# A change to a kernel

A Trainium2 kernel in raw Bass. Each change is traced through the code before it is run; then its result is given, and at the end why.

## The inputs

From the reference program:

~~~python
kernel_name = 'mk_decoder_postln_d1_seqx_r4_a7d312'
~~~

The reference program's inputs, by name, type and shape:

~~~text
x: float32 [16, 128, 256]
ctx_1024: float32 [16, 128, 256]
L0_attn_A: float32 [64, 64]
L0_attn_Bw: float32 [64, 256]
L0_attn_Bb: float32 [64]
L0_attn_Cw: float32 [256, 64]
L0_attn_Cb: float32 [256]
L0_attn_Dw: float32 [256, 256]
L0_attn_Db: float32 [256]
L0_attn_W_ih: float32 [384, 256]
L0_attn_b_ih: float32 [384]
L0_attn_W_hh: float32 [384, 128]
L0_attn_b_hh: float32 [384]
L0_attn_proj_w: float32 [256, 128]
L0_attn_proj_b: float32 [256]
L0_attn_gate_w: float32 [2, 256]
L0_attn_gate_b: float32 [2]
L0_xattn_Wq: float32 [256, 256]
L0_xattn_Wk: float32 [256, 256]
L0_xattn_Wv: float32 [256, 256]
L0_ffn_gate_w: float32 [256, 8]
L0_ffn_gate_b: float32 [8]
L0_ffn_w1: float32 [8, 256, 1024]
L0_ffn_b1: float32 [8, 1024]
L0_ffn_w2: float32 [8, 1024, 256]
L0_ffn_b2: float32 [8, 256]
~~~

## The kernel

This version passes the check below. Parts that the changes do not touch are left out, as marked.

~~~python
from contextlib import ExitStack
import concourse.bass as bass
from concourse import mybir
F32 = mybir.dt.float32
U32 = mybir.dt.uint32
F16 = mybir.dt.float16
BF16 = mybir.dt.bfloat16
ALU = mybir.AluOpType
ACT = mybir.ActivationFunctionType
AX = mybir.AxisListType
B, N, D = 16, 128, 256
SSM, RNN = 64, 128
FF, E = 1024, 8
S = B * N
CAP = int(1.25 * S / E)
CT = -(-CAP // 128)
P = 128
ST = P // B
TILES = S // P
CH = 2 * ST
CHUNKS = N // CH
HD = D // P
# ... lines 23 to 26 left out
W_TOP = 2.0 ** 7
TINY = 1e-24
# ... lines 29 to 38 stand in the diff
_at = 0
for _name, _w in (("ident", P), ("cosq", N), ("sinq", N), ("cosk", N), ("sink", N), ("mask", N),
# ... lines 41 to 45 left out
def mk_decoder_kernel(nc, xtok, xT, ctxT, consts, AbE, BwT, CwE, DwT, W_ihT, b_rows, bsel, iota, W_hhT, projT,
                      gateT, gate_b, WqT, WkT, WvT, rgwT, rgb, w1, b1, w2, b2, out):
    x2_d = nc.dram_tensor("x2_d", (S, D), F32, kind="Internal").ap()
    ybuf = nc.dram_tensor("ybuf", (2 * S, D), F32, kind="Internal").ap()
    with ExitStack() as ctx:
        def sb(name, shape, dt=F32):
            return ctx.enter_context(nc.sbuf_tensor(name, shape, dt))
# ... lines 53 to 69 left out
        pw = sb("pw", [RNN, D])
        bz = sb("bz", [3 * 32, RNN + D])
        bzp = sb("bzp", [3 * 32, RNN + D], BF16)
        bzq = sb("bzq", [3 * 32, RNN + D], BF16)
        bst = sb("bst", [3 * 32, 512], F16)
        iota16 = sb("iota16", [P, P + E * CT], F16)
        ones16 = sb("ones16", [3 * 32, P], F16)
        gw = sb("gw", [P, HD, 2])
        gb = sb("gb", [P, 2])
        wq = sb("wq", [P, HD, D])
# ... lines 80 to 90 left out
        xfin_t = [sb(f"xfin_t{j}", [P, HD, P]) for j in range(2)]
        xres = [sb(f"xres{j}", [P, D]) for j in range(2)]
        hist = [sb(f"hist{j}", [RNN, ST * 2 * B]) for j in range(2)]
# ... lines 94 to 121 left out
        cq = sb("cq", [P, 2 * N])
        gxs = sb("gxs", [P, 2])
        s1a = sb("s1a", [P, D])
        s1b = sb("s1b", [P, D])
        st1 = sb("st1", [P, 6])
# ... lines 127 to 132 stand in the diff
        tm = sb("tm", [P, 4, 2 * P])
        wsq = tm[:, 0:HD, :]
        qr = sb("qr", [P, HD, 2 * P])
        qp = [sb(f"qp{i}", [P, HD, 2 * P], F16) for i in range(2)]
        ret = sb("ret", [P, B, CH])
        rp = [sb(f"rp{i}", [P, B, CH], F16) for i in range(2)]
# ... lines 139 to 141 left out
        mv2 = sb("mv2", [P, 2, 2])
        ve2 = sb("ve2", [P, 2])
        rs2 = sb("rs2", [P, 2])
        x2 = sb("x2", [P, TILES, D])
# ... lines 146 to 200 left out
        zero = sb("zero", [P, D])
# ... lines 202 to 207 left out
        bank = [ctx.enter_context(nc.psum_tensor(f"bank{i}", [P, 512], F32)) for i in range(8)]
        RZ = bank[0:2]
        NS = bank[2:4]
        FB = bank[4]
        QB = bank[5]
        TB = bank[6]
        SC = bank[7]
        NW = 2 * ST * B
        names = ("w_hh w_k w_v w_rec w_fin w_att w_late w_in w_sel pz_ready c_load ctx_load0 ctx_load1 ctx_load2 ctx_load3 xin0 xin1 xfin0 xfin1 xres0 xres1 "
# ... lines 217 to 225 stand in the diff
        def ev(ap):
            return ap.rearrange("p (c two) -> p c two", two=2)[:, :, 0]
        def od(ap):
            return ap.rearrange("p (c two) -> p c two", two=2)[:, :, 1]
        def k_products(i):
            return ktm if i % 2 == 0 else x2[:].rearrange("p k d -> p (k d)")[:, 0:2048].rearrange("p (a b) -> p a b", a=4)
# ... lines 232 to 241 left out
        def halves(bk):
            return bk[:, 0:2 * (P + E)].rearrange("p (h c) -> p h c", h=2)[:, :, 0:P]
# ... lines 244 to 249 left out
        def _(sp):
# ... lines 251 to 318 left out
            for r in range(3):
                sp.wait_ge(q[f"ost{r}"], 16 * len(range(r, CHUNKS, 3)))
        @block.gpsimd
        def _(pool):
            def rot_k(i):
                pool.wait_ge(q["k_mul"], 4 * (i + 1))
                t = k_products(i)
                pool.tensor_tensor(kT[:, 0, bass.ts(i, 512)], t[:, 0, :], t[:, 1, :], ALU.subtract).then_inc(q["k_rot"], 1)
                pool.tensor_tensor(kT[:, 1, bass.ts(i, 512)], t[:, 2, :], t[:, 3, :], ALU.add).then_inc(q["k_rot"], 1)
            def rstd(var, eps, out_, ready, done, scratch, n):
                pool.wait_ge(var, n)
                pool.tensor_tensor(scratch[0], scratch[1], epst[:, 0:scratch[0].shape[-1]], ALU.add).then_inc(eps, 1)
                pool.wait_ge(eps, n)
# ... lines 332 to 368 stand in the diff
            pool.wait_ge(q["init_v"], INIT_V)
# ... lines 370 to 385 stand in the diff
                w = slice(j * TILES, (j + 1) * TILES)
                pool.wait_ge(q["hi1_ready"], j + 1)
                pool.tensor_tensor(hit[:, w, :], hi1[:, w, :], con("tok").unsqueeze(2).to_broadcast([P, TILES, E * CT]),
# ... lines 389 to 393 left out
            pool.wait_ge(q["x2_st"], 16 * CHUNKS)
# ... lines 395 to 428 left out
            def rstd_3(c):
                pool.wait_ge(q["var3"], c + 1)
                pool.tensor_tensor(ng3[:, c, :], zero[:, 0:2], mv3[:, c, :, 0], ALU.subtract).then_inc(q["neg3"], 1)
                pool.tensor_tensor(ve3[:], mv3[:, c, :, 1], epst[:, 0:2], ALU.add).then_inc(q["eps3"], 1)
# ... lines 433 to 443 left out
        def _(act):
            def rec(g, j, s):
                t = CH * g + ST * j + s
                act.wait_ge(q["rz_ready"], t + 1)
                nc.scalar.activation(od(rzb[:]), RZ[j][:, s * 2 * B:(s + 1) * 2 * B], ACT.Sigmoid).then_inc(q["r_ready"], 1)
# ... lines 449 to 471 stand in the diff
            def w_square(i):
                if i == 0:
# ... lines 474 to 479 left out
                nc.scalar.activation(wsq, (wq, wk, wv)[i][:], ACT.Square, accum_out=sq[:, i:i + 1]).then_inc(q["wsqs"], 1)
            def v_out(b):
                act.wait_ge(q["v_mm"], b + 1)
                nc.scalar.copy(vt[:, b, :], v_bank(b)[:, 0:D]).then_inc(q["v_copy"], 1)
# ... lines 484 to 490 left out
            def high(piece):
                i = int(piece[1:])
                if piece[0] == "k":
                    act.wait_ge(q["k_rot"], i + 1)
                    dst, src, k = kp[0][:, i % 2, bass.ts(i // 2, 512)], kT[:, i % 2, bass.ts(i // 2, 512)], 1
                else:
# ... lines 497 to 517 stand in the diff
                        if 2 <= s < 10:
                            c_square(2 * s - 4)
# ... lines 520 to 526 stand in the diff
                        if s == 1:
                            act.wait_ge(q["scl_done"], 1)
                        for n, piece in enumerate(PIECES):
                            if HI_STEP[n] == s:
                                high(piece)
            act.dma_start(wih[:], W_ihT.rearrange("(h p) r -> p h r", p=P)).then_inc(q["w_in"], 16)
            act.dma_start(whh[:], W_hhT).then_inc(q["w_hh"], 16)
            act.dma_start(bst[:], bsel).then_inc(q["w_sel"], 16)
# ... lines 535 to 547 stand in the diff
                        act.wait_ge(q[f"w{p // 2 + 1}l{j}"], 16 * i + 16)
                    src = quarter(w1t[j], w2t[j], p)
                    if p > 1 or not (isinstance(e, int) and e == 0):
# ... lines 551 to 556 left out
            def w_high(e, j, p):
                if p == 0:
                    act.wait_ge(q["wscl_ready"], 4 * e + 1)
                nc.scalar.activation(quarter(w1p[j][0], w2p[j][0], p), quarter(w1t[j], w2t[j], p), ACT.Copy,
                                     scale=wscl[j][:, p // 2:p // 2 + 1]).then_inc(q["w_hi"], 1)
            def exponentials(part, a, b):
# ... lines 563 to 569 stand in the diff
            squares(0, 0, 0)
            exponentials(1, TILES - 4, TILES)
            squares(1, 1, 0)
            def rows_high(e, j):
                act.wait_ge(q["xtr_ready"], e + 1)
                for h in range(HD):
                    nc.scalar.copy(xp[j][0][:, h, :], bank[h][:, 0:CAP]).then_inc(q["xhi_ready"], 1)
            def hidden(e, j, f):
# ... lines 578 to 582 left out
                nc.scalar.activation(h32[:, f % 4, :], bank[2 + f % 4][:, 0:CAP], ACT.Relu,
                                     bias=b1s[j][:, f:f + 1]).then_inc(q["h32_ready"], 1)
            def expert(i, j):
# ... lines 586 to 599 left out
                for h in range(HD):
                    nc.scalar.activation(yT[:, h, :], bank[6 + h][:, 0:CAP], ACT.Identity, scale=wund[j][:],
                                         bias=b2t[:, bass.ds(e * HD + h, 1)]).then_inc(q["yT_ready"], 1)
# ... lines 603 to 610 left out
            def weighted(c):
                act.wait_ge(q[f"yl{c}"], 32)
                nc.scalar.activation(yg[c][:, 0, :], yg[c][:, 0, :], ACT.Copy, scale=wt[:, 0, 2 * c:2 * c + 1]).then_inc(q["c_w"], 1)
            weighted(0)
            weighted(1)
            for c in range(CHUNKS):
# ... lines 617 to 621 left out
                for i in range(2):
                    last = nc.scalar.activation(ot[c % 3][:, i, :], cb[(2 * c + i) % 4], ACT.Identity,
                                                bias=nm3[:, c, i:i + 1], scale=rs3[:, c, i:i + 1])
                last.then_inc(q["o_ready"], 1)
        @block.tensor
        def _(pe):
            def mm(out_, lhsT, rhs, start=True, stop=True):
# ... lines 629 to 634 stand in the diff
                mm(RZ[j][:, 0:NW], bzq[:, 0:RNN], bst[:, 0:NW], start, False)
                return mm(NS[j][:, 0:NW], bzq[:, 0:RNN], bst[:, NW:2 * NW], start, False)
            def in_half(j, h):
                for i in range(3):
                    if i < 2:
                        o = RZ[j][:, 0:NW].rearrange("p (s i b) -> p i s b", i=2, b=B)[:, i]
# ... lines 641 to 644 left out
            def in_b(j):
                in_half(j, 1).then_inc(q["in_done"], 1)
            def rec(g, j, s, first=False):
# ... lines 648 to 656 left out
                if first:
# ... lines 658 to 660 left out
                    mm(RZ[j][:, 3 * P:3 * P + 16], ones16[:], no[:, 0:16], False, False).then_inc(q["rz_ready"], 1)
                    mm(NS[j][:, NW:NW + 16], ones16[:], no[:, 0:16], False, False).then_inc(q["ns_ready"], 1)
# ... lines 663 to 669 left out
                pe.wait_ge(q["h2_done"], t + 1)
# ... lines 671 to 673 left out
            def fin_a(n, j):
                pe.wait_ge(q[f"xfin{j}"], 16 * ((n - j) // 2 + 1) if isinstance(n, int) else 8 * n + (16 - 8 * j))
                if not isinstance(n, int) or n >= 1:
# ... lines 677 to 689 stand in the diff
                    for h in range(HD):
                        last = mm(TB[:, h * 256 + j * P:h * 256 + (j + 1) * P], x1[j][:, h * P:(h + 1) * P], con("perm"))
                last.then_inc(q["x1tr_ready"], 1)
            def q_proj(c, o):
# ... lines 694 to 702 stand in the diff
                    pe.wait_ge(q["x2_ready"], 2 * c + 1)
                if part == 0:
                    pe.wait_ge(q["ql_ready"], 2 * c + 2)
                for b in range(part * B // 2, (part + 1) * B // 2):
                    for i, (x, y, h) in enumerate((x, y, h) for x, y in PAIRS for h in range(HD)):
                        last = mm(bk[:].rearrange("p (c x) -> p c x", c=2)[:, :, b * CH:(b + 1) * CH], kp[x][:, h, b * N:(b + 1) * N],
                                  twice(of_batch(qp[y][:, h, :], b)), i == 0, i == 5)
                if part == 1:
                    last.then_inc(q["sc_ready"], 1)
            def mix(c, part, drain=False):
                bk = (NS[1], RZ[1]) if drain else (QB, SC)
                if part == 0:
                    pe.wait_ge(q["rl_ready"], c + 1)
                for b in range(part * B // 2, (part + 1) * B // 2):
                    for h in range(HD):
                        for i, (x, y) in enumerate(PAIRS):
                            last = mm(bk[h][:].rearrange("p (c j b t) -> p c j b t", c=2, j=2, b=B)[:, :, :, b, :],
                                      vp[x][:, b, h * P:(h + 1) * P], twice(rp[y][:, b, :]), i == 0, i == 2)
                if part == 1:
                    last.then_inc(q["pv_ready"], 1)
            def back(c):
                pe.wait_ge(q["res_ready"], 2 * c + 2)
                for j, bk in enumerate((QB, SC)):
                    for h in range(HD):
                        last = mm(bk[:, h * P:h * P + P + E], sT[:, h, j * P:(j + 1) * P], rgi[:, h, :], h == 0, h == 1)
                last.then_inc(q["back_ready"], 1)
# ... lines 729 to 736 left out
            def v_mm(b):
# ... lines 738 to 741 left out
                elif b > 0:
                    pe.wait_ge(q["v_copy"], b if b < V_EARLY else b - 1)
                for h in range(HD):
                    last = mm(v_bank(b)[:, 0:D], ctxb[:, h, b * N:(b + 1) * N], wv[:, h, :], h == 0, h == 1)
                last.then_inc(q["v_mm"], 1)
            def sums():
# ... lines 748 to 761 stand in the diff
                        pe.wait_ge(q["wsplit"], 2)
# ... lines 763 to 802 stand in the diff
                            pe.wait_ge(q["w_k"], 16)
                        if s == 1:
# ... lines 805 to 807 left out
                        if s in V_FIRST:
# ... lines 809 to 815 stand in the diff
                        if s == 15:
                            pe.wait_ge(q["kv_lo"], 16)
            no = zero[:].bitcast(F16)[0:3 * 32, :]
            pe.wait_ge(q["pz_ready"], 2)
            for i in range(PE_WARM):
                mm(SC[:], ones16[:], no)
# ... lines 822 to 826 left out
            in_b(0)
            pe.wait_ge(q["bsplit"], 4)
            pe.wait_ge(q["w_sel"], 32)
# ... lines 830 to 849 stand in the diff
            q_proj(c, 1)
            mix(c - 1, 1)
            scores(c, 0, True)
            scores(c, 1, True)
            back(c - 1)
            mix(c, 0, True)
            mix(c, 1, True)
            pe.wait_ge(q["x2_ready"], 2 * c + 1)
            back(c)
            pe.wait_ge(q["rt"], RT_CUM)
# ... lines 860 to 862 left out
            last.then_inc(q["rmm"], 1)
            def norms(e, j, bk=1):
                pe.wait_ge(q["wsq_ready"], 5 * e + 5)
                mm(bank[bk][:, 384:390], ones[:], wsum2[j][:].rearrange("p w k -> p (w k)")).then_inc(q["wnsum"], 1)
# ... lines 867 to 946 left out
        def _(dve):
            def rec(g, j, s):
# ... lines 949 to 952 left out
                nc.vector.tensor_tensor_scan(ub[:], rzb[:, 0:2 * B], NS[j][:, s * 32:s * 32 + 32], 0.0,
                                             ALU.mult, ALU.add).then_inc(q["npre_ready"], 1)
                nc.vector.tensor_scalar(ev(mb[:]), od(rzb[:, 2 * B:4 * B]), hneg[:, 0:1], hup[:, 0:1], ALU.mult, ALU.add)
                nc.vector.tensor_tensor(od(mb[:]), od(rzb[:, 2 * B:4 * B]), h_of(pj, ps), ALU.mult).then_inc(q["zh_ready"], 1)
# ... lines 957 to 961 left out
                nc.vector.tensor_tensor_scan(h1[:], nb[:], mb[:], 0.0, ALU.mult, ALU.add).then_inc(q["h1_done"], 1)
                nc.vector.tensor_tensor_scan(hist[j][:, s * 32:(s + 1) * 32], nb[:], mb[:], 0.0, ALU.mult, ALU.add).then_inc(q["hist_done"], 1)
                dve.wait_ge(q["hist_done"], t + 1)
                nc.vector.tensor_tensor(h2[:], h_of(j, s), od(h1[:]), ALU.subtract).then_inc(q["h2_done"], 1)
# ... lines 966 to 975 stand in the diff
                nc.vector.bn_stats(st1[:], s1b[:]).then_inc(q["stat1"], 1)
                dve.wait_ge(q["init_v"], INIT_V)
                dve.wait_ge(q["stat1"], n + 1)
                nc.vector.bn_aggr(mv1[:], st1[:]).then_inc(q["var1"], 1)
# ... lines 980 to 992 stand in the diff
                    nc.vector.tensor_tensor(qp[1][:, h, :], qr[:, h, :], qp[0][:, h, :], ALU.subtract).then_inc(q["ql_ready"], 1)
            def ret_low(c):
                dve.wait_ge(q["rh_ready"], c + 1)
                nc.vector.tensor_tensor(rp[1][:], ret[:], rp[0][:], ALU.subtract).then_inc(q["rl_ready"], 1)
            def decay(c, bk=SC):
                dve.wait_ge(q["sc_ready"], c + 1)
                m = con("mask")[:, bass.ts(c, CH)].unsqueeze(1).to_broadcast([P, B, CH])
                nc.vector.tensor_tensor(ret[:], bk[:, 0:B * CH].rearrange("p (b t) -> p b t", t=CH), m,
                                        ALU.mult).then_inc(q["ret_ready"], 1)
            def residual(c, h, bk=(QB, SC)):
                if h == 0:
                    dve.wait_ge(q["x1R_ready"], c + 1)
                    dve.wait_ge(q["pv_ready"], c + 1)
                nc.vector.scalar_tensor_tensor(sT[:, h, :], bk[h][:, 0:256], und[:, 2:3], x1R[:, h, :],
                                               ALU.mult, ALU.add).then_inc(q["res_ready"], 1)
            def stats_2(c):
                dve.wait_ge(q["back_ready"], c + 1)
                for i, bk in enumerate((QB, SC)):
                    for h in range(HD):
                        last = nc.vector.bn_stats(st2[:, i, h, :], halves(bk)[:, h, :])
                last.then_inc(q["stat2"], 1)
            def var_2(c):
                dve.wait_ge(q["init_v"], INIT_V)
                dve.wait_ge(q["stat2"], c + 1)
                for i in range(2):
                    last = nc.vector.bn_aggr(mv2[:, i, :], st2[:, i, :, :])
                last.then_inc(q["var2"], 1)
            def logits(c, j):
                if j == 0:
                    dve.wait_ge(q["rstd2"], c + 1)
                bk = (QB, SC)[j]
                nc.vector.scalar_tensor_tensor(lg[:, bass.ds(2 * c + j, 1), :].rearrange("p o e -> p (o e)"), bk[:, P:P + E], rs2[:, j:j + 1],
                                               rgbt[:], ALU.mult, ALU.add).then_inc(q["lg_ready"], 1)
            def norm_2(c, j):
                bk = (QB, SC)[j]
                nc.vector.tensor_scalar(x2[:, bass.ds(2 * c + j, 1), :].rearrange("p o (h d) -> p (o h) d", h=HD), halves(bk), mv2[:, j, 0:1],
                                        rs2[:, j:j + 1], ALU.subtract, ALU.mult).then_inc(q["x2_ready"], 1)
# ... lines 1030 to 1050 left out
                nc.vector.tensor_scalar(nrm[:], nrm[:], TINY, None, ALU.max).then_inc(q["nrm_done"], 1)
# ... lines 1052 to 1055 left out
            def tables():
                dve.wait_ge(q["scl_done"], 1)
                nc.vector.tensor_scalar(cq[:], cst[:, CC["cosq"][0]:CC["sinq"][1]], scl[:, 0:1], None, ALU.mult).then_inc(q["scl_done"], 1)
# ... lines 1059 to 1063 left out
            def low(n):
                i = int(PIECES[n][1:])
                dve.wait_ge(q["kv_hi"], n + 1)
                if PIECES[n][0] == "k":
                    w = bass.ts(i // 2, 512)
                    dst, src, first, k = kp[1][:, i % 2, w], kT[:, i % 2, w], kp[0][:, i % 2, w], 1
                else:
# ... lines 1071 to 1077 stand in the diff
                        if s == 0:
# ... lines 1079 to 1110 stand in the diff
                        if s == 10:
                            dve.wait_ge(q["w_fin"], 16 * 5)
# ... lines 1113 to 1124 stand in the diff
                                low(n)
            nc.vector.memset(ones16[:], 1.0).then_inc(q["pz_ready"], 1)
            nc.vector.memset(zero[:], 0.0).then_inc(q["pz_ready"], 1)
            nc.vector.memset(rzb[:], 0.0).then_inc(q["init_v"], 1)
            nc.vector.memset(nb[:], 0.0).then_inc(q["init_v"], 1)
            nc.vector.memset(hist[1][:], 0.0).then_inc(q["init_v"], 1)
# ... lines 1131 to 1138 left out
            nc.vector.tensor_tensor(bzr, bz[:], bzp[:], ALU.subtract).then_inc(q["bsplit"], 1)
            nc.vector.tensor_copy(bzq[0:32, :], bzp[0:32, :])
            dve.wait_ge(q["bsplit"], 2)
            nc.vector.tensor_copy(bzq[64:96, :], bzr[64:96, :]).then_inc(q["bsplit"], 1)
            nc.vector.tensor_copy(bzq[32:64, :], bzr[32:64, :])
            dve.wait_ge(q["bsplit"], 3)
            nc.vector.tensor_tensor(bzq[64:96, :], bzr[64:96, :], bzq[64:96, :], ALU.subtract).then_inc(q["bsplit"], 1)
# ... lines 1146 to 1155 left out
            nc.vector.scalar_tensor_tensor(whp[1][:], whh[:], hdown[:, 0:1], whp[0][:], ALU.mult, ALU.subtract).then_inc(q["wsplit"], 1)
            dve.wait_ge(q["init_p"], INIT_P)
            nc.vector.memset(h1[:], 0.0).then_inc(q["h1_done"], 1)
# ... lines 1159 to 1168 stand in the diff
            fuse(n, 1, 0)
            fuse(n, 1, 1)
# ... lines 1171 to 1176 stand in the diff
                ins.then_inc(q["rt"], 1)
                dve.wait_ge(q["rt"], step[0])
            def soften(a, b, part):
                def bk(ap):
                    return ap.unsqueeze(2).to_broadcast([P, b - a, E])
                t = slice(a, b)
                dve.wait_ge(q["lg_ready"], b)
# ... lines 1184 to 1186 left out
                dve.wait_ge(q["ract"], part + 1)
# ... lines 1188 to 1360 left out
def _constants():
# ... lines 1362 to 1372 left out
    scale = base[None, :].astype(np.float64) ** (pos[:, None] / 512.0)
# ... lines 1374 to 1446 left out
~~~

## The check

Each version is built for the chip and then run in the instruction-level simulator with its race detector on. The run must end, and the outputs must be finite and agree with the reference within bounds. A version can fail by a data race, a semaphore race, a deadlock, NaN or inf, wrong values, a read of memory that it has not written, or a refusal by the build. The simulator fills memory that was never written with NaN and refuses most reads of bytes that still belong to an earlier tile.

## Change 1, to the kernel above

~~~diff
--- before.py
+++ after.py
@@ -29,10 +29,10 @@
 PAIRS = ((0, 0), (1, 0), (0, 1))
 V_FIRST = (1, 3, 9, 11)
 V_EARLY = len(V_FIRST)
-V_SLOTS = (2, 4, 6, 7, 9, 11)
+V_SLOTS = (2, 4, 6, 7, 10, 11)
 PIECES = ("k0", "k1", "k2", "k3", "k4", "k5", "v0", "v1", "k6", "v2", "k7", "v3", "v4", "v5", "v6", "v7")
 HI_STEP = (1, 1, 2, 2, 3, 3, 4, 5, 5, 6, 8, 8, 9, 10, 12, 13)
-LO_STEP = (2, 3, 4, 5, 6, 6, 7, 7, 8, 8, 9, 9, 10, 13, 13, 14)
+LO_STEP = (2, 3, 4, 5, 6, 6, 7, 7, 8, 8, 11, 11, 11, 13, 13, 14)
 RET_DOWN = 2.0 ** -8
 PE_WARM = 6
 CC = {}
@@ -127,6 +127,10 @@
         mv1 = sb("mv1", [P, 2])
         ve1 = sb("ve1", [P, 1])
         rs1 = sb("rs1", [P, 1])
+        ng1 = sb("ng1", [P, 1])
+        nm1 = sb("nm1", [P, 1])
+        ng2 = sb("ng2", [P, 2])
+        nm2 = sb("nm2", [P, 2])
         x1 = [sb(f"x1_{j}", [P, D]) for j in range(2)]
         x1T = sb("x1T", [P, HD, 2 * P])
         x1R = sb("x1R", [P, HD, 2 * P])
@@ -217,9 +221,9 @@
                  "init_v init_p hscale wsplit pw_ready bsplit k_mm k_mul k_rot v_mm v_copy wsqs csqs nsum cguard nrm_done inv_done scl_done gcent "
                  "kv_hi kv_lo "
                  "in_done rz_ready ns_ready r_ready sg_ready npre_ready n_ready zh_ready h1_done hist_done h2_done hs_done "
-                 "fin_ready gx_ready fuse_a fuse_b stat1 var1 eps1 rstd1 x1_ready x1tr_ready x1T_ready x1R_ready "
+                 "gate_ready fin_ready gx_ready fuse_a fuse_b stat1 var1 eps1 neg1 pow1 rstd1 shift1 x1_ready x1tr_ready x1T_ready x1R_ready "
                  "q_ready qmul_ready qr_ready qh_ready ql_ready sc_ready ret_ready rh_ready rl_ready pv_ready res_ready back_ready "
-                 "stat2 var2 eps2 rstd2 lg_ready x2_ready rt ract rmm "
+                 "stat2 var2 eps2 neg2 rstd2 shift2 lg_ready x2_ready rt ract rmm "
                  "zrow x2_st hi_ready hi1_ready hit_ready ws_ready ix_ready imm imm_read gix_ready xe0 xe1 w1l0 w1l1 w2l0 w2l1 xtr_ready xhi_ready xlo_ready h_mm h32_ready h_hi h_lo y_mm wsq_ready wnsum wnrm_ready winv_ready wscl_ready w_hi w_lo yT_ready ytr_ready yt_ready yst0 yst1 "
                  "yl0 yl1 yl2 yl3 yl4 yl5 yl6 yl7 c_w c_even c_odd c_b stat3 var3 eps3 neg3 pow3 rstd3 o_ready ost0 ost1 ost2")
         q = {n: sem(n) for n in names.split()}
@@ -332,37 +336,52 @@
                 pool.tensor_tensor(out_, scratch[0], mhalf[:, 0:scratch[0].shape[-1]], ALU.pow).then_inc(done, 1)
             def rstd_1(n):
                 rstd(q["var1"], q["eps1"], rs1[:], None, q["rstd1"], (ve1[:], mv1[:, 1:2]), n + 1)
-            def rot_q(c):
-                for h, op in enumerate((ALU.subtract, ALU.add)):
-                    pool.wait_ge(q["qmul_ready"], 2 * c + h + 1)
-                    pool.tensor_tensor(qr[:, h, :], tm[:, 2 * h, :], tm[:, 2 * h + 1, :], op).then_inc(q["qr_ready"], 1)
-            def q_low(c):
-                for h in range(HD):
-                    pool.wait_ge(q["qh_ready"], 2 * c + h + 1)
-                    pool.tensor_tensor(qp[1][:, h, :], qr[:, h, :], qp[0][:, h, :], ALU.subtract).then_inc(q["ql_ready"], 1)
-            def ret_low(c):
-                pool.wait_ge(q["rh_ready"], c + 1)
-                pool.tensor_tensor(rp[1][:], ret[:], rp[0][:], ALU.subtract).then_inc(q["rl_ready"], 1)
+            def rot_q(c, h):
+                pool.wait_ge(q["qmul_ready"], 2 * c + 2)
+                op = (ALU.subtract, ALU.add)[h]
+                pool.tensor_tensor(qr[:, h, :], tm[:, 2 * h, :], tm[:, 2 * h + 1, :], op).then_inc(q["qr_ready"], 1)
+            def q_low(c, h):
+                pool.wait_ge(q["qh_ready"], 2 * c + h + 1)
+                pool.tensor_tensor(qp[1][:, h, :], qr[:, h, :], qp[0][:, h, :], ALU.subtract).then_inc(q["ql_ready"], 1)
             def rstd_2(c):
                 rstd(q["var2"], q["eps2"], rs2[:], None, q["rstd2"], (ve2[:], mv2[:, :, 1]), c + 1)
-            def iteration(g, A, M):
-                if A:
-                    rstd_1(2 * g - 2)
-                    if not M:
-                        rot_k(3)
-                    rstd_1(2 * g - 1)
-                if A and not M:
-                    for i in range(8):
-                        pool.dma_start(ybuf[i * 4 * P:(i + 1) * 4 * P, :].rearrange("(k p) d -> p k d", p=P),
-                                       zero[:].unsqueeze(1).to_broadcast([P, 4, D])).then_inc(q["zrow"], 16)
-                if M:
-                    ret_low(g - 2)
-                if A:
-                    rot_q(g - 1)
-                if M:
-                    rstd_2(g - 2)
-                if A:
-                    q_low(g - 1)
+            def shift_1(g):
+                pool.tensor_tensor(ng1[:], zero[:, 0:1], mv1[:, 0:1], ALU.subtract).then_inc(q["neg1"], 1)
+                pool.wait_ge(q["neg1"], g - 1)
+                pool.wait_ge(q["rstd1"], 2 * g - 1)
+                pool.tensor_tensor(nm1[:], ng1[:], rs1[:], ALU.mult).then_inc(q["shift1"], 1)
+            def shift_2(c):
+                pool.tensor_tensor(ng2[:], zero[:, 0:2], mv2[:, :, 0], ALU.subtract).then_inc(q["neg2"], 1)
+                pool.wait_ge(q["neg2"], c + 1)
+                pool.wait_ge(q["rstd2"], c + 1)
+                pool.tensor_tensor(nm2[:], ng2[:], rs2[:], ALU.mult).then_inc(q["shift2"], 1)
+            def behind(g, s):
+                pool.wait_ge(q["h2_done"], CH * g + s + 2)
+            def iteration(g):
+                rstd_1(2 * g - 2)
+                shift_1(g)
+                rstd_1(2 * g - 1)
+                behind(g, 11)
+                rot_q(g - 1, 0)
+                behind(g, 12)
+                rot_q(g - 1, 1)
+                behind(g, 13)
+                q_low(g - 1, 0)
+                rstd_2(g - 2)
+                shift_2(g - 2)
+                behind(g, 14)
+                q_low(g - 1, 1)
+            def second():
+                rstd_1(0)
+                rot_k(3)
+                rstd_1(1)
+                for i in range(8):
+                    pool.dma_start(ybuf[i * 4 * P:(i + 1) * 4 * P, :].rearrange("(k p) d -> p k d", p=P),
+                                   zero[:].unsqueeze(1).to_broadcast([P, 4, D])).then_inc(q["zrow"], 16)
+                for h in range(HD):
+                    rot_q(0, h)
+                for h in range(HD):
+                    q_low(0, h)
             pool.memset(ones[:], 1.0).then_inc(q["init_p"], 1)
             pool.memset(mhalf[:], -0.5).then_inc(q["init_p"], 1)
             pool.memset(epst[:], EPS).then_inc(q["init_p"], 1)
@@ -370,16 +389,15 @@
             pool.wait_ge(q["init_p"], INIT_P)
             for i in range(3):
                 rot_k(i)
-            iteration(0, False, False)
             pool.wait_ge(q["nrm_done"], 1)
             pool.tensor_tensor(inv[:], nrm[:], mhalf[:], ALU.pow).then_inc(q["inv_done"], 1)
-            iteration(1, True, False)
+            second()
             with pool.Fori(2, CHUNKS) as g:
-                iteration(g, True, True)
+                iteration(g)
             rstd_1(TILES - 2)
             rstd_1(TILES - 1)
-            ret_low(CHUNKS - 2)
-            rot_q(CHUNKS - 1)
+            for h in range(HD):
+                rot_q(CHUNKS - 1, h)
             rstd_2(CHUNKS - 2)
             rstd_2(CHUNKS - 1)
             for j in range(2):
@@ -449,23 +467,30 @@
                 nc.scalar.activation(sgb[:], RZ[j][0:SSM, NW + s * B:NW + (s + 1) * B], ACT.Sigmoid).then_inc(q["sg_ready"], 1)
                 act.wait_ge(q["npre_ready"], t + 1)
                 nc.scalar.activation(od(nb[:]), od(ub[:]), ACT.Tanh).then_inc(q["n_ready"], 1)
-            def gates(n):
-                act.wait_ge(q["fin_ready"], n + 1)
+            def gates(n, j):
+                act.wait_ge(q["gate_ready"], n + 1)
                 for i in range(2):
-                    nc.scalar.activation(gxs[:, i:i + 1], TB[:, i:i + 1], ACT.Sigmoid, bias=gb[:, i:i + 1]).then_inc(q["gx_ready"], 1)
-            def x1T_copy(c):
+                    nc.scalar.activation(gxs[:, i:i + 1], RZ[j][:, 3 * P + i:3 * P + i + 1], ACT.Sigmoid, bias=gb[:, i:i + 1]).then_inc(q["gx_ready"], 1)
+            def x1T_copy(c, h):
                 act.wait_ge(q["x1tr_ready"], c + 1)
-                for h in range(HD):
-                    nc.scalar.copy(x1T[:, h, :], TB[:, h * 256:(h + 1) * 256]).then_inc(q["x1T_ready"], 1)
+                nc.scalar.copy(x1T[:, h, :], TB[:, h * 256:(h + 1) * 256]).then_inc(q["x1T_ready"], 1)
             def x1R_copy(c, first=False):
                 act.wait_ge(q["x1T_ready"], 2 * c + 2)
                 if not first:
                     act.wait_ge(q["res_ready"], 2 * c)
                 nc.scalar.copy(x1R[:], x1T[:]).then_inc(q["x1R_ready"], 1)
-            def q_high(c):
-                for h in range(HD):
-                    act.wait_ge(q["qr_ready"], 2 * c + h + 1)
-                    nc.scalar.copy(qp[0][:, h, :], qr[:, h, :]).then_inc(q["qh_ready"], 1)
+            def q_high(c, h):
+                act.wait_ge(q["qr_ready"], 2 * c + h + 1)
+                nc.scalar.copy(qp[0][:, h, :], qr[:, h, :]).then_inc(q["qh_ready"], 1)
+            def norm_1(g):
+                act.wait_ge(q["shift1"], g - 1)
+                nc.scalar.activation(x1[0][:], s1b[:], ACT.Identity, bias=nm1[:], scale=rs1[:]).then_inc(q["x1_ready"], 1)
+            def norm_2(c, j):
+                if j == 0:
+                    act.wait_ge(q["shift2"], c + 1)
+                    act.wait_ge(q["lg_ready"], 2 * c + 2)
+                nc.scalar.activation(x2[:, bass.ds(2 * c + j, 1), :].rearrange("p o (h d) -> p (o h) d", h=HD), halves((QB, SC)[j]), ACT.Identity,
+                                     bias=nm2[:, j:j + 1], scale=rs2[:, j:j + 1]).then_inc(q["x2_ready"], 1)
             def ret_high(c):
                 act.wait_ge(q["ret_ready"], c + 1)
                 nc.scalar.copy(rp[0][:], ret[:]).then_inc(q["rh_ready"], 1)
@@ -497,21 +522,43 @@
                     act.wait_ge(q["v_copy"], 2 * i + 2)
                     dst, src, k = vp[0][:, 2 * i:2 * i + 2, :], vt[:, 2 * i:2 * i + 2, :], 2
                 nc.scalar.activation(dst, src, ACT.Copy, scale=scl[:, k:k + 1]).then_inc(q["kv_hi"], 1)
-            def iteration(g, A, M):
+            def iteration(g):
+                for s in range(CH):
+                    rec(g, s // ST, s % ST)
+                    if s == 1:
+                        gates(2 * g - 1, 1)
+                    if s == 2:
+                        norm_1(g)
+                    if s == 6:
+                        ret_high(g - 2)
+                        x1T_copy(g - 1, 0)
+                    if s == 7:
+                        x1T_copy(g - 1, 1)
+                    if s == 12:
+                        x1R_copy(g - 1)
+                    if s == 13:
+                        q_high(g - 1, 0)
+                        gates(2 * g, 0)
+                    if s == 14:
+                        q_high(g - 1, 1)
+                    if s == 15:
+                        norm_2(g - 2, 0)
+                        norm_2(g - 2, 1)
+            def early(g, A):
                 for s in range(CH):
                     rec(g, s // ST, s % ST)
                     if A and s == 1:
-                        gates(2 * g - 1)
-                    if M and s == 6:
-                        ret_high(g - 2)
+                        gates(2 * g - 1, 1)
                     if A and s == 7:
-                        x1T_copy(g - 1)
+                        x1T_copy(g - 1, 0)
+                        x1T_copy(g - 1, 1)
                     if A and s == 11:
-                        x1R_copy(g - 1, not M)
+                        x1R_copy(g - 1, True)
                     if s == 13:
-                        gates(2 * g)
+                        gates(2 * g, 0)
                     if A and s == 14:
-                        q_high(g - 1)
+                        q_high(g - 1, 0)
+                        q_high(g - 1, 1)
                     if not A:
                         if s in V_FIRST:
                             v_out(V_FIRST.index(s))
@@ -520,7 +567,7 @@
                             c_square(2 * s - 3)
                         if 10 <= s < 13:
                             w_square(s - 10)
-                    elif not M:
+                    else:
                         if s in V_SLOTS:
                             for b in range(2):
                                 v_out(V_EARLY + 2 * V_SLOTS.index(s) + b)
@@ -535,13 +582,14 @@
             act.wait_ge(q["init_v"], INIT_V)
             act.wait_ge(q["init_p"], INIT_P)
             nc.scalar.activation(warm[:], epst[:, 0:1], ACT.Sigmoid)
-            iteration(0, False, False)
-            iteration(1, True, False)
+            early(0, False)
+            early(1, True)
             with act.Fori(2, CHUNKS) as g:
-                iteration(g, True, True)
-            gates(TILES - 1)
+                iteration(g)
+            gates(TILES - 1, 1)
             ret_high(CHUNKS - 2)
-            x1T_copy(CHUNKS - 1)
+            x1T_copy(CHUNKS - 1, 0)
+            x1T_copy(CHUNKS - 1, 1)
             def squares(e, j, i):
                 for p in range(4):
                     if p % 2 == 0:
@@ -563,7 +611,8 @@
                 act.wait_ge(q["rt"], RT_EXP[part])
                 nc.scalar.activation(pe_[:, a:b, :], pe_[:, a:b, :], ACT.Exp).then_inc(q["ract"], 1)
             exponentials(0, 0, TILES - 4)
-            q_high(CHUNKS - 1)
+            q_high(CHUNKS - 1, 0)
+            q_high(CHUNKS - 1, 1)
             x1R_copy(CHUNKS - 1)
             ret_high(CHUNKS - 1)
             act.wait_ge(q["w_late"], 80)
@@ -629,6 +678,8 @@
                 return nc.tensor.matmul(out_, lhsT, rhs, start=start, stop=stop, skip_group_check=True)
             def in_a(n, j):
                 pe.wait_ge(q[f"xin{j}"], 16 * ((n - j) // 2 + 1) if isinstance(n, int) else 8 * n + (16 - 8 * j))
+                if not isinstance(n, int) or n >= 2:
+                    pe.wait_ge(q["gx_ready"], 2 * n - 2)
                 in_bias(j)
                 in_half(j, 0)
             def in_bias(j, start=True):
@@ -677,13 +728,13 @@
                     pe.wait_ge(q["fuse_b"], n)
                 mm(FB[:, 0:D], hsb[j][:], cwe[:], True, False)
                 mm(FB[:, 0:D], xfin_t[j][:, 0, :], dw[:, 0, :], False, False)
-                mm(FB[:, D:2 * D], ones16[:], bzq[:, RNN:RNN + D], False, False)
+                for h in range(HD):
+                    last = mm(RZ[j][:, 3 * P:3 * P + 2], xfin_t[j][:, h, :], gw[:, h, :], h == 0, h == 1)
+                last.then_inc(q["gate_ready"], 1)
             def fin_b(n, j):
                 mm(FB[:, 0:D], xfin_t[j][:, 1, :], dw[:, 1, :], False, True)
-                mm(FB[:, D:2 * D], od(hist[j][:]), pw[:], False, True)
-                for h in range(HD):
-                    last = mm(TB[:, 0:2], xfin_t[j][:, h, :], gw[:, h, :], h == 0, h == 1)
-                last.then_inc(q["fin_ready"], 1)
+                mm(FB[:, D:2 * D], ones16[:], bzq[:, RNN:RNN + D], False, False)
+                mm(FB[:, D:2 * D], od(hist[j][:]), pw[:], False, True).then_inc(q["fin_ready"], 1)
             def x1_tr(c):
                 pe.wait_ge(q["x1_ready"], 2 * c + 2)
                 for j in range(2):
@@ -694,9 +745,8 @@
                 if o == 0:
                     pe.wait_ge(q["x1T_ready"], 2 * c + 2)
                 for h in range(HD):
-                    last = mm(TB[:, o * 256:(o + 1) * 256], wq[:, h, o * P:(o + 1) * P], x1T[:, h, :], h == 0, h == 1)
-                if o == 1:
-                    last.then_inc(q["q_ready"], 1)
+                    last = mm((TB, FB)[o][:, 0:256], wq[:, h, o * P:(o + 1) * P], x1T[:, h, :], h == 0, h == 1)
+                last.then_inc(q["q_ready"], 1)
             def scores(c, part, drain=False):
                 bk = NS[0] if drain else SC
                 if part == 0 and not drain:
@@ -748,14 +798,44 @@
                 pe.wait_ge(q["wsqs"], 3)
                 pe.wait_ge(q["csqs"], HD * B)
                 pe.wait_ge(q["w_late"], 80)
-                pe.wait_ge(q["gx_ready"], 2)
+                pe.wait_ge(q["v_copy"], V_EARLY)
                 mm(TB[:, 64:67], ones[:], sq[:, 0:3])
                 for h in range(HD):
                     mm(TB[:, 96:96 + B], ones[:], sq[:, 3 + h * B:3 + (h + 1) * B], h == 0, h == 1)
                 for h in range(HD):
                     last = mm(TB[:, 72:72 + E], ones[:], rgw[:, h, :], h == 0, h == 1)
                 last.then_inc(q["nsum"], 1)
-            def iteration(g, A, M, has_next):
+            def iteration(g, has_next):
+                for s in range(CH):
+                    rec(g, s // ST, s % ST)
+                    if s == 0:
+                        fin_a(2 * g - 1, 1)
+                    if s == 1:
+                        fin_b(2 * g - 1, 1)
+                    if s in (2, 3):
+                        scores(g - 2, s - 2)
+                    if s == 4:
+                        in_a(2 * g + 1, 1)
+                    if s == 5:
+                        x1_tr(g - 1)
+                    if s == 6:
+                        in_b(1)
+                    if s in (7, 10):
+                        mix(g - 2, (s - 7) // 3)
+                    if s in (8, 9):
+                        q_proj(g - 1, s - 8)
+                    if s == 11:
+                        pe.wait_ge(q["qmul_ready"], 2 * g)
+                        fin_a(2 * g, 0)
+                    if s == 12:
+                        back(g - 2)
+                    if s == 13:
+                        fin_b(2 * g, 0)
+                    if has_next and s == 14:
+                        in_a(2 * g + 2, 0)
+                    if has_next and s == 15:
+                        in_b(0)
+            def early(g, A):
                 for s in range(CH):
                     rec(g, s // ST, s % ST, not A and s == 0)
                     if not A and s == 0:
@@ -763,40 +843,29 @@
                     if A and s == 0:
                         fin_a(2 * g - 1, 1)
                     if A and s == 1:
-                        pe.wait_ge(q["gx_ready"], 4 * g - 2)
-                        if not M:
-                            pe.wait_ge(q["gcent"], 1)
-                            pe.wait_ge(q["nrm_done"], 1)
+                        pe.wait_ge(q["gcent"], 1)
+                        pe.wait_ge(q["nrm_done"], 1)
                         fin_b(2 * g - 1, 1)
-                    if M and s in (2, 4):
-                        scores(g - 2, (s - 2) // 2)
                     if s == 3:
                         in_a(2 * g + 1, 1)
                     if s == 5:
                         in_b(1)
                     if A and s == 6:
-                        pe.wait_ge(q["gx_ready"], 4 * g)
                         x1_tr(g - 1)
-                    if M and s in (7, 9):
-                        mix(g - 2, (s - 7) // 2)
-                    if A and s in (8, 10):
-                        q_proj(g - 1, (s - 8) // 2)
-                    if M and s == 11:
-                        back(g - 2)
+                    if A and s in (8, 9):
+                        q_proj(g - 1, s - 8)
                     if s == 12:
                         if not A:
                             pe.wait_ge(q["w_fin"], 16 * 5)
                             pe.wait_ge(q["pw_ready"], 1)
+                        else:
+                            pe.wait_ge(q["qmul_ready"], 2 * g)
                         fin_a(2 * g, 0)
                     if s == 13:
-                        if A:
-                            pe.wait_ge(q["qmul_ready"], 2 * g)
-                        else:
-                            pe.wait_ge(q["v_copy"], V_EARLY)
                         fin_b(2 * g, 0)
-                    if has_next and s == 14:
+                    if s == 14:
                         in_a(2 * g + 2, 0)
-                    if has_next and s == 15:
+                    if s == 15:
                         in_b(0)
                     if not A:
                         if s == 0:
@@ -809,7 +878,7 @@
                             v_mm(V_FIRST.index(s))
                         if s == 15:
                             sums()
-                    elif not M:
+                    else:
                         if s in V_SLOTS:
                             for b in range(2):
                                 v_mm(V_EARLY + 2 * V_SLOTS.index(s) + b)
@@ -830,20 +899,19 @@
             pe.wait_ge(q["init_v"], INIT_V)
             pe.wait_ge(q["init_p"], INIT_P)
             in_bias(0, False)
-            iteration(0, False, False, True)
-            iteration(1, True, False, True)
+            early(0, False)
+            early(1, True)
             with pe.Fori(2, CHUNKS - 1) as g:
-                iteration(g, True, True, True)
-            iteration(CHUNKS - 1, True, True, False)
+                iteration(g, True)
+            iteration(CHUNKS - 1, False)
             c = CHUNKS - 1
             pe.wait_ge(q["hs_done"], N + 1)
             pe.wait_ge(q["h2_done"], N + 1)
             fin_a(TILES - 1, 1)
-            pe.wait_ge(q["gx_ready"], 2 * TILES - 2)
             fin_b(TILES - 1, 1)
             scores(c - 1, 0)
             scores(c - 1, 1)
-            pe.wait_ge(q["gx_ready"], 2 * TILES)
+            pe.wait_ge(q["qmul_ready"], 2 * c)
             x1_tr(c)
             mix(c - 1, 0)
             q_proj(c, 0)
@@ -966,10 +1034,13 @@
             def fuse(n, j, part):
                 if part == 0:
                     dve.wait_ge(q["gx_ready"], 2 * n + 2)
+                    dve.wait_ge(q["fin_ready"], n + 1)
                     dve.wait_ge(q[f"xres{j}"], 16 * ((n - j) // 2 + 1) if isinstance(n, int) else 8 * n + (16 - 8 * j))
                     nc.vector.scalar_tensor_tensor(s1a[:], FB[:, 0:D], gxs[:, 0:1], xres[j][:], ALU.mult, ALU.add).then_inc(q["fuse_a"], 1)
                 else:
                     dve.wait_ge(q["fuse_a"], n + 1)
+                    if not isinstance(n, int):
+                        dve.wait_ge(q["x1_ready"], n)
                     nc.vector.scalar_tensor_tensor(s1b[:], FB[:, D:2 * D], gxs[:, 1:2], s1a[:], ALU.mult, ALU.add).then_inc(q["fuse_b"], 1)
             def stats_1(n):
                 dve.wait_ge(q["fuse_b"], n + 1)
@@ -980,13 +1051,17 @@
             def norm_1(n, j):
                 dve.wait_ge(q["rstd1"], n + 1)
                 nc.vector.tensor_scalar(x1[j][:], s1b[:], mv1[:, 0:1], rs1[:], ALU.subtract, ALU.mult).then_inc(q["x1_ready"], 1)
-            def rotate(c, h):
-                dve.wait_ge(q["q_ready"], c + 1)
-                for i, (half, w) in enumerate(((0, 0), (1, 1)) if h == 0 else ((1, 0), (0, 1))):
-                    tab = cq[:, bass.ds(c * CH + w * N, CH)].rearrange("p (j t) -> p j t", j=2).unsqueeze(2).to_broadcast([P, 2, B, ST])
-                    last = nc.vector.tensor_tensor(tm[:, 2 * h + i, :].rearrange("p (j b t) -> p j b t", j=2, b=B),
-                                                   TB[:, half * 256:(half + 1) * 256].rearrange("p (j b t) -> p j b t", j=2, b=B), tab, ALU.mult)
-                last.then_inc(q["qmul_ready"], 1)
+            def turn(c, o, i):
+                dve.wait_ge(q["q_ready"], 2 * c + o + 1)
+                n, w = ((0, 0), (2, 1), (3, 0), (1, 1))[2 * o + i]
+                tab = cq[:, bass.ds(c * CH + w * N, CH)].rearrange("p (j t) -> p j t", j=2).unsqueeze(2).to_broadcast([P, 2, B, ST])
+                last = nc.vector.tensor_tensor(tm[:, n, :].rearrange("p (j b t) -> p j b t", j=2, b=B),
+                                               (TB, FB)[o][:, 0:256].rearrange("p (j b t) -> p j b t", j=2, b=B), tab, ALU.mult)
+                if i == 1:
+                    last.then_inc(q["qmul_ready"], 1)
+            def rotate(c, o):
+                for i in range(2):
+                    turn(c, o, i)
             def q_low(c):
                 for h in range(HD):
                     dve.wait_ge(q["qh_ready"], 2 * c + h + 1)
@@ -1071,7 +1146,41 @@
                     w = slice(2 * i, 2 * i + 2)
                     dst, src, first, k = vp[1][:, w, :], vt[:, w, :], vp[0][:, w, :], 2
                 nc.vector.scalar_tensor_tensor(dst, src, scl[:, k:k + 1], first, ALU.mult, ALU.subtract).then_inc(q["kv_lo"], 1)
-            def iteration(g, A, M):
+            def iteration(g):
+                for s in range(CH):
+                    rec(g, s // ST, s % ST)
+                    if s == 0:
+                        stats_1(2 * g - 2)
+                    if s in (1, 2):
+                        fuse(2 * g - 1, 1, s - 1)
+                    if s == 3:
+                        stats_1(2 * g - 1)
+                    if s == 4:
+                        norm_1(2 * g - 1, 1)
+                    if s == 5:
+                        decay(g - 2)
+                    if s == 6:
+                        ret_low(g - 2)
+                    if s == 8:
+                        turn(g - 1, 0, 0)
+                    if s == 9:
+                        turn(g - 1, 0, 1)
+                        turn(g - 1, 1, 0)
+                    if s == 10:
+                        turn(g - 1, 1, 1)
+                        residual(g - 2, 0)
+                    if s == 11:
+                        residual(g - 2, 1)
+                    if s == 12:
+                        stats_2(g - 2)
+                    if s == 13:
+                        var_2(g - 2)
+                    if s in (13, 14):
+                        fuse(2 * g, 0, s - 13)
+                    if s == 15:
+                        logits(g - 2, 0)
+                        logits(g - 2, 1)
+            def early(g, A):
                 for s in range(CH):
                     rec(g, s // ST, s % ST)
                     if A:
@@ -1079,32 +1188,16 @@
                             stats_1(2 * g - 2)
                         if s == 1:
                             norm_1(2 * g - 2, 0)
-                        if s == 2:
-                            fuse(2 * g - 1, 1, 0)
-                        if s == 3:
-                            fuse(2 * g - 1, 1, 1)
-                    if A:
+                        if s in (2, 3):
+                            fuse(2 * g - 1, 1, s - 2)
                         if s == 4:
                             stats_1(2 * g - 1)
                         if s == 5:
                             norm_1(2 * g - 1, 1)
-                    if M:
-                        if s == 5:
-                            decay(g - 2)
-                        if s == 10:
-                            residual(g - 2, 0)
-                            residual(g - 2, 1)
-                    if A and s in (11, 12):
-                        rotate(g - 1, s - 11)
-                    if M:
-                        if s == 13:
-                            stats_2(g - 2)
-                            var_2(g - 2)
+                        if s in (9, 10):
+                            rotate(g - 1, s - 9)
                     if s in (14, 15):
                         fuse(2 * g, 0, s - 14)
-                        if M:
-                            logits(g - 2, s - 14)
-                            norm_2(g - 2, s - 14)
                     if not A:
                         if s >= 1:
                             k_rotate(s - 1)
@@ -1113,12 +1206,12 @@
                             nc.vector.tensor_scalar(pw[:], pw[:], hdown[:, 0:1], None, ALU.mult).then_inc(q["pw_ready"], 1)
                         if s == 15:
                             norms()
-                    elif not M:
+                    else:
                         if s == 0:
                             k_rotate(15)
                         if s == 1:
                             scales()
-                        if s == 10:
+                        if s == 8:
                             tables()
                         for n in range(len(PIECES)):
                             if LO_STEP[n] == s:
@@ -1159,10 +1252,10 @@
             nc.vector.memset(h2[:], 0.0).then_inc(q["h2_done"], 1)
             nc.vector.memset(mb[:], 0.0).then_inc(q["hs_done"], 1)
             nc.vector.memset(st2[:], 0.0).then_inc(q["x2_ready"], 1)
-            iteration(0, False, False)
-            iteration(1, True, False)
+            early(0, False)
+            early(1, True)
             with dve.Fori(2, CHUNKS) as g:
-                iteration(g, True, True)
+                iteration(g)
             n, c = TILES - 1, CHUNKS - 1
             stats_1(n - 1)
             norm_1(n - 1, 0)
@@ -1171,6 +1264,7 @@
             decay(c - 1)
             stats_1(n)
             norm_1(n, 1)
+            ret_low(c - 1)
             step = [0]
             def then(ins):
                 step[0] += 1
~~~

### Trace

1. Hunks in order.
- V_SLOTS and LO_STEP move a few early v and kv_lo slots.
- New SBUF: ng1, nm1 [P,1]; ng2, nm2 [P,2].
- New semaphores: gate_ready, neg1, pow1, shift1, neg2, shift2.
- Pool: ret_low leaves; rot_q and q_low are split per half; shift_1, shift_2 and behind appear.
- ACT: gates read RZ[j] columns 384 and 385 instead of TB; norm_1 (even tiles) and norm_2 come from DVE; x1T_copy and q_high are split.
- PE: gate matmuls move to fin_a and RZ[j]; q_proj half 1 goes to FB, and q_ready counts per half; waits on gx_ready move.
- DVE: turn replaces rotate's body; ret_low is taken over; fuse gains fin_ready and x1_ready waits.

2. Gate matmul in RZ[j]: `mm(RZ[j][:, 3 * P:3 * P + 2], ..., h == 0, h == 1)`. NW = 256, and sgb uses 256 to 384, so columns 384 and 385 are disjoint. But h == 0 starts a group, and the Trainium skill's PSUM page says that this clears written bits over the whole bank in the quadrants written. Does that break a live accumulation? fin_a(2g-1,1) runs at s=0, while rec uses RZ[0]; RZ[1] was last used at the previous s=15 and is refilled by in_a(2g+1,1) at s=4. fin_a(2g,0) runs at s=11, while rec uses RZ[1]; in_a(2g+2,0) comes at s=14. Both refills begin with in_bias at start=True. In early, fin_a is at s=0 and 12, in_a at 3 and 14. No live group is cut.

3. The gate read against the refill: in_a waits `gx_ready, 2 * n - 2`. gates(n) brings the count to 2n+2. For n=2g+1 the wait is 4g, met by gates(2g-1). For n=2g+2 it is 4g+2, met by gates(2g). Early: n=2 needs 2 (gates(0) at s=13), n=3 needs 4 (gates(1) at s=1 of g=1). The same-bank conflict is closed. Old ACT reads of RZ[1] at step 15 precede the new write: rec at s=0 waits h2_done t+1, which the previous step's tanh feeds, and that follows sgb on ACT's FIFO.

4. FB: fin_a starts columns 0:D, then fin_b puts the bias into D:2D with start False, over bits that were cleared, and accumulates hist. Those values stand. q_proj(g-1,1) at s=9 starts in FB; the last FB readers are fuse(2g-1). x1_tr waits x1_ready 2g, hence norm_1(2g-1), hence both fuses. fin_a(2g,0) follows `qmul_ready, 2 * g`; turn(g-1,1,1) makes it 2(g-1)+2 = 2g. Fuse now waits `fin_ready, n + 1` for FB and gx_ready for gxs. gxs is overwritten only after gate_ready, and fin_a waits fuse_b first.

5. TB: x1_tr(g-1) at s=5 overwrites what turn(g-2,0) read; the previous trip's qmul wait at s=11 covers it. Early g=1 is covered for sums by nrm_done and gcent. After the loop the explicit `qmul_ready, 2 * c` (14) covers it. sums now waits `v_copy, V_EARLY` in place of the wait before fin_b. v_bank's lines are left out; the printed waits do not contradict this.

6. Rotation arithmetic: turn writes tm0 = q0·cos, tm2 = q0·sin, tm3 = q1·cos, tm1 = q1·sin. rot_q computes tm0-tm1 and tm2+tm3, as before. Since tm1 now comes last, does rot_q half 0 start too soon? It waits `2 * c + 2`, so both turns are complete. Overwriting tm next trip: rot_q, q_high(g-2), x1T_copy(g-1), q_proj, q_ready make a chain. q_ready now rises twice per chunk and turn waits 2c+o+1, consistently.

7. cq in early(1): tables() moves to s=8, rotate starts at s=9. rec(9) stands between with its wait on hist_done, an increment issued by DVE after the table write, so the read is ordered. In the step body the rotate test comes before tables, but at different s.

8. Even-tile norm on ACT, g=2: stats_1(2) gives var1=3; rstd_1(2) gives rstd1=3; shift_1 waits neg1 1 and rstd1 3; shift1=1; ACT waits g-1=1. x1_ready goes from 2 to 3. DVE fuse(3) part 1 waits x1_ready 3 before rewriting s1b, so ACT has read s1b, nm1 and rs1. Later stats_1(3) and rstd_1(3) rewrite mv1 and rs1 behind that same wait. norm_1(3) then gives 4. fuse(4) waits 4. At g=7 the counts end at 14, and the DVE tail makes 15 and 16. Increments from two engines alternate under these waits, so none can stand in for another.

9. norm_2 on ACT: shift2 c+1 and lg_ready 2c+2 put it after DVE's reads of QB and SC. x2_ready starts at 1 and reaches 2c+3; scores(c) waits 2c+1, so PE does not rewrite SC early. nm2, rs2 and mv2 are rewritten only after a later back, behind that wait. The x2 scratch used by k_products(3) is finished: high(k7) waits k_rot 8 on ACT itself. Tail norm_2(6) and (7) are outside the printed diff; DVE's norm_2 remains defined.

10. Does any pair wait on each other in a trip? DVE fuse part 1 at s=2 waits for ACT's norm at s=2, which needs pool and DVE s=0. decay s=5, ret_high and ret_low s=6, mix s=7: forward. q_proj s=8 needs ACT s=7; turns at 8 to 10 need PE s=8 and 9; fin_a at s=11 needs DVE s=10; residual 10 and 11 needs mix at s=10; back s=12; x1R_copy s=12 needs res_ready 2g-2 from DVE s=11. behind(g,11) is 16g+13, reached when step 11 ends, h2_done starting at 1. Pool's rot_q then feeds q_high and gates at ACT s=13; fuse at DVE s=13 follows. var_2 precedes that fuse, rstd_2 precedes logits at s=15, and norm_2 follows rec 15. At g=7, behind(7,14) is 128, and 129 is reached.

11. Early slots: v pairs 4-5 to 14-15 come at s=2,4,6,7,10,11; v6 and v7 high at 12 and 13, low at 13 and 14. LO_STEP is never before HI_STEP and is monotonic, so kv_hi n+1 is met. kv_lo 16 at PE s=15 is met after DVE s=14.

12. Removed pool ret_low(CHUNKS-2): DVE's tail adds `ret_low(c - 1)`, the same index, before mix(c-1) can pass rl_ready. ACT reaches ret_high(6) after gates(15) only, so no cycle. The final ret_low was already DVE's, in unprinted lines. New operands are fp32 [P,1] scalars and SBUF tensors on pool; no pool operand lies in PSUM. The new SBUF tensors hold 24 bytes per partition.

13. Weighed: no printed line yields a fault. The riskiest new access is the gate group in RZ[j], closed by in_a's `gx_ready, 2 * n - 2` and the start=True of in_bias. What is unseen is v_bank and the drain. The forecast is a pass.

Verdict before the run: it passes the check (chance of passing: 83 in 100).

### Result

The version passed the check. It also gave the right result on a Trainium2 chip.

## Why change 1 passed

A near version deadlocked:

~~~text
DeadlockException: Deadlock detected!
simulate(): machine quiescent with 57 timeline(s) still parked — deadlock:
  core 0 I-1173: parked on SemWait { wait: SyncWait { sync_type: semaphore, id: 172, ant_name: Some("qr_ready"), wait_mode: sem_ge_imm, wait_value: Some(15), wait_reg: None }, receive_overhead_ns: 8 }
  core 0 I-167: parked on SemWait { wait: SyncWait { sync_type: semaphore, id: 189, ant_name: Some("x2_ready"), wait_mode: sem_ge_imm, wait_value: Some(15), wait_reg: None }, receive_overhead_ns: 0 }
[cut]
~~~

From that version to this one:

~~~diff
--- before.py
+++ after.py
@@ -1265,4 +1265,5 @@
             stats_1(n)
             norm_1(n, 1)
+            ret_low(c - 1)
             step = [0]
             def then(ins):
~~~

The easiest place to break was the tail of `rl_ready`. The change deletes the Pool tail's `ret_low(CHUNKS - 2)`. The DVE loop runs `ret_low(g - 2)` for g = 2 to 7, which gives six increments. PE's `mix(c - 1, 0)` after the loop is `mix(6, 0)` and waits for `rl_ready` 7. DVE's added `ret_low(c - 1)` supplies the seventh, after `decay(c - 1)` and ACT's `ret_high(CHUNKS - 2)`, neither of which needs that mix. In the starting kernel the Pool line supplied it.

The near version lacks only that line. PE then likely parks before `q_proj(c, 0)`, so `q_ready` and `qmul_ready` stop, and Pool's `rot_q(CHUNKS - 1, h)` never raises `qr_ready` to 15, the value `q_high(7, 0)` waits for in the message. `back(6)` is also never issued, so no `norm_2(6)` raises `x2_ready` to the 15 of the second parked wait; which engine parks there is not shown. The `rl_ready` wait itself is not in the printed part of the message.

The deciding rule comes from the code: the increments moved to another engine must still cover every wait, those after the loop included.

The trace in hindsight. Step 12 decided it: the same index is supplied on DVE before PE's wait, with no cycle. It did not count `rl_ready`: six from the loop, seven needed. Two details are false. Step 5, "the previous trip's qmul wait at s=11 covers it": for g = 2 the previous trip is `early(1, True)`, whose wait stands at s=12. Step 10, "Pool's rot_q then feeds q_high and gates": `gates` waits for `gate_ready`, raised by PE's `fin_a`. The other recounted numbers agree. Step 5's `v_bank`, step 9's tail and step 12's "final ret_low" rested on left-out lines; the pass shows that they held in the run.

To carry over. When a per-chunk helper moves from one engine to another, count its semaphore's increments through the loop and the tail against the last wait, since a deleted tail call on the old engine needs its match on the new one.
